# A change to a kernel

A Trainium2 kernel in raw Bass. Each change is traced through the code before it is run; then its result is given, and at the end why.

## The inputs

From the reference program:

~~~python
kernel_name = 'mk_adj_resnorm_d2_adj_r2_6ed1b0'
~~~

The reference program's inputs, by name, type and shape:

~~~text
x: float32 [8, 1024, 128]
adj: int32 [1024, 1024]
L0_gnn_W: float32 [128, 128]
L0_gnn_a: float32 [256, 1]
L1_gnn_wq: float32 [128, 128]
L1_gnn_bq: float32 [128]
L1_gnn_wk: float32 [128, 128]
L1_gnn_bk: float32 [128]
L1_gnn_wv: float32 [128, 128]
L1_gnn_bv: float32 [128]
L1_gnn_wo: float32 [128, 128]
L1_gnn_bo: float32 [128]
~~~

## The kernel

This version passes the check below. Parts that the changes do not touch are left out, as marked.

~~~python
import concourse.bass as bass
from concourse import mybir
from contextlib import ExitStack
F32 = mybir.dt.float32
BF16 = mybir.dt.bfloat16
F8 = mybir.dt.float8e4
F32R = mybir.dt.float32r
I32 = mybir.dt.int32
ACT = mybir.ActivationFunctionType
ALU = mybir.AluOpType
AX = mybir.AxisListType
B, N, F = 8, 1024, 128
H, D = 4, 32
P = 128
T = N // P
HALF = 512
NH = N // HALF
U = H * T
SQ = 32
EPS = 1e-5
SLOPE = 0.2
# ... lines 22 to 35 stand in the diff
class Chain:
    def __init__(self, engine, sem, start):
        self.engine, self.sem, self.at = engine, sem, start
    def __call__(self, instruction):
        instruction.then_inc(self.sem, 1)
# ... lines 41 to 44 left out
        self.before, self.total = {}, 0
# ... lines 46 to 49 left out
PREP0 = Steps("x_in*1 xT xT_out h h_out s2 s2_out")
NORM = " stats aggr eps pow norm store*1"
TILE0 = Steps("in*2 xT xT_out s1 s1_out z lrelu bias e max neg exp pT pT_out agg rec y" + NORM)
PREP1 = Steps("x_in*1 xT xT_out k k_out v v_out")
HEAD = Steps("s e max some neg exp pT pT_out agg least rec rec_some o")
TILE1 = Steps("in*2 xT xT_out q q_out bias " + " ".join(f"head{h}_{n}" for h in range(H) for n in HEAD.before)
              + " oT oT_out proj y bo" + NORM)
BATCH_STEPS = PREP0.total + T * TILE0.total + PREP1.total + T * TILE1.total
def build(nc, x, adj, W, a, wq, bq, wk, bk, wv, bv, wo, bo, ident_in, out):
    ctx = ExitStack()
    with ctx:
        def sb(name, shape, dt):
            return ctx.enter_context(nc.sbuf_tensor(name, shape, dt))
        def sem(name):
            return ctx.enter_context(nc.semaphore(name))
        ident = sb("ident", [P, P], F32)
        ident16 = sb("ident16", [P, P], BF16)
        ones16 = sb("ones16", [P, P], BF16)
        w_t = sb("w_t", [P, 5, P], F32)
        w_aug = sb("w_aug", [P, F + 2], F32)
        mean_of = sb("mean_of", [P, P], F32)
# ... lines 71 to 80 left out
        xnat = sb("xnat", [P, T, F], F32)
        xT = sb("xT", [P, N], F32)
        haug = sb("haug", [P, T, F + 1], F32)
        hsum = sb("hsum", [P, F], F32)
        hmean = sb("hmean", [P, F], F32)
        s12 = sb("s12", [P, T, 2], F32)
        e_s2 = sb("e_s2", [P, T], F32)
        e_s2s = sb("e_s2s", [P, T], F32)
        p0 = sb("p0", [P, T, N], F32)
        adj_in = p0[:, :, :].bitcast(I32)
        y0 = sb("y0", [P, T, F], F32)
        e_s1 = y0[:, :, :].rearrange("p t c -> p (t c)")
        rec0 = sb("rec0", [P, T], F32)
        x1 = sb("x1", [P, T, F], F32)
        x1T = xT
        x1_flat = x1[:, :, :].rearrange("p t c -> p (t c)")
        qk = sb("qk", [P, 4, N], F32R)
        q_st = sb("q_st", [P, H, N], F32R)
        k_st = sb("k_st", [P, H, N], F32R)
        v_nat = x1T[:, :].rearrange("p (t c) -> p t c", c=F)
# ... lines 101 to 114 left out
        y1 = sb("y1", [P, T, F], F32)
        y1_flat = y1[:, :, :].rearrange("p t c -> p (t c)")
        stats = sb("stats", [P, 2, T, 6], F32)
        lnw = sb("lnw", [P, 2, 6, T], F32)
# ... lines 119 to 125 left out
        col = sb("col", [P, 8], F32)
        ps_s = [ctx.enter_context(nc.psum_tensor(f"ps_s{i}", [P, N], F32)) for i in range(2)]
        ps_o = [ctx.enter_context(nc.psum_tensor(f"ps_o{i}", [P, HALF], F32)) for i in range(2)]
        ps_ac = ctx.enter_context(nc.psum_tensor("ps_ac", [P, HALF], F32))
        ps_b = ctx.enter_context(nc.psum_tensor("ps_b", [P, HALF], F32))
# ... lines 131 to 141 left out
        a_job = sem("a_job")
        a_evac = sem("a_evac")
        e_ready = sem("e_ready")
        hsum_ready = sem("hsum_ready")
        p0_raw = sem("p0_raw")
        p0_ready = sem("p0_ready")
        p0_by_dve = sem("p0_by_dve")
        y0_job = sem("y0_job")
        y0_evac = sem("y0_evac")
# ... lines 151 to 156 stand in the diff
        x1T_evac = sem("x1T_evac")
        qk_hi = sem("qk_hi")
        qk_lo = sem("qk_lo")
        v_evac = sem("v_evac")
        v_ready = sem("v_ready")
# ... lines 162 to 171 left out
        y1_evac = sem("y1_evac")
        out_ready = sem("out_ready")
# ... lines 174 to 177 left out
        s12_chain = sem("s12_chain")
# ... lines 179 to 182 left out
        out_v = out.rearrange("b (p t) f -> b p t f", t=T)
        g_adj, g_z, g_e = adj_in[:, 0, :], p0[:, 1, :], p0[:, 2, :]
        g_bias, g_p, g_pT = p0[:, 3, :], p0[:, 4, :], p0[:, 5, :]
        g_x, g_xT, g_qT, g_o = y1[:, 0, :], y1[:, 1, :], y1[:, 2, :], y1[:, 3, :]
        g_oT, g_y, g_wa2 = y1[:, 4, :], y1[:, 5, :], y1[:, 6, :]
        g_h, g_s2, g_kT, g_v = y0, x1_flat, num, v_nat
        block = ctx.enter_context(nc.Block())
        def mask_bank(nt):
            return ps_s[nt % 2][:, (nt // 2 % 2) * HALF:(nt // 2 % 2 + 1) * HALF].bitcast(BF16)
        def first_batch(b):
            return isinstance(b, int) and b == 0
        def last_batch(b):
# ... lines 195 to 202 stand in the diff
            return T * (b - 1) + tiles
        def unit(b, k):
            return b * U + k + 1
        def y1_count(b, j=0):
            return 1 + 2 * b + j
# ... lines 208 to 214 left out
        def _(sync):
            nc.sync.dma_start(ident[:, :], ident_in).then_inc(loaded, 16)
# ... lines 217 to 224 left out
            nc.sync.dma_start(xnat[:, :, :], x_v[0]).then_inc(x_loaded, 16)
# ... lines 226 to 228 left out
            def held(count):
                return count if isinstance(count, int) else sync.snap(count)
            def load_x(b):
                rows = x_v[held(b)]
                sync.wait_ge(x_lonely, held(T * b))
                nc.sync.dma_start(xnat[:, :, :], rows).then_inc(x_loaded, 16)
            def stack(b, h, wait_scores=True):
                rows = slice(h * D, (h + 1) * D)
                parts, used = held(2 * NH * (b + 1)), held(unit(b - 1, T * (h + 1) - 1))
                if h == 0:
                    sync.wait_ge(qk_lo, parts)
                if wait_scores:
                    sync.wait_ge(s_ready, used)
                for r in range(4):
                    at = slice(r * D, (r + 1) * D)
# ... lines 244 to 250 stand in the diff
                if more_b:
                    for h in range(H):
                        stack(b + 1, h)
                if more_x:
                    load_x(b + 3)
                store(b)
            def general_path():
                adj_t = adj.rearrange("(p t) m -> p t m", t=T)
                with sync.Fori(0, B) as b:
                    xb, ob = x_v[b], out_v[b]
                    sync.wait_ge(turn, 1 + b * BATCH_STEPS)
                    nc.sync.dma_start(xnat[:, :, :], xb).then_inc(turn, 16)
                    with sync.Fori(0, T) as t:
# ... lines 264 to 267 left out
                        nc.sync.dma_start(out_v[b, :, t, :], g_y).then_inc(turn, 16)
                    sync.wait_ge(turn, prep1(b))
                    nc.sync.dma_start(xnat[:, :, :], ob).then_inc(turn, 16)
                    with sync.Fori(0, T) as t:
                        sync.wait_ge(turn, tile1(b, t))
                        nc.sync.dma_start(g_adj, adj_t[:, t, :]).then_inc(turn, 16)
                        nc.sync.dma_start(g_x, out_v[b, :, t, :]).then_inc(turn, 16)
                        sync.wait_ge(turn, tile1(b, t) + TILE1.before["store"])
                        nc.sync.dma_start(out_v[b, :, t, :], g_y).then_inc(turn, 16)
                sync.wait_ge(turn, 1 + B * BATCH_STEPS)
# ... lines 278 to 286 left out
            sync.wait_ge(out_stored, 1 + 16 * B)
# ... lines 288 to 292 left out
        def _(pe):
            mm, tr = nc.tensor.matmul, nc.tensor.transpose
            def setup():
# ... lines 296 to 301 left out
                mm(ps_ac[:, 0:2], w_t[:, 0, :], a12[:, :], start=True, stop=True).then_inc(set_pe, 1)
            def setup_mask(nt):
                pe.wait_ge(set_dve, 2 + nt + 1)
                if nt >= 4:
                    pe.wait_ge(mask_ready, nt - 3)
                for mt in range(T):
                    last = tr(mask_bank(nt)[:, mt * P:(mt + 1) * P], adj01[:, nt, mt:N:T], ident16[:, :])
                last.then_inc(mask_job, 1)
            def setup_degrees():
                pe.wait_ge(mask_ready, T)
                for nt in range(T):
                    for mt in range(T):
                        last = mm(ps_s[1][:, nt:nt + 1], mask01[:, mt, nt * P:(nt + 1) * P],
                                  ones16[:, 0:1], start=mt == 0, stop=mt == T - 1)
                last.then_inc(degrees_job, 1)
            def setup_degree_rows():
                for c in range(NH):
                    for mt in range(T):
# ... lines 320 to 352 stand in the diff
                lo, hi = H_JOBS[j]
                if i < 2:
                    pe.wait_ge(p0_ready, masked_by_pool(b, T // 2 * (i + 1)))
                    if isinstance(b, int) and b < 2:
                        pe.wait_ge(p0_by_dve, T // 2 * b + T // 4 * (i + 1))
                if i == 0:
                    if bank_free is not None:
                        pe.wait_ge(v_evac, bank_free)
# ... lines 361 to 398 stand in the diff
                h, c, pair = k // T, k // GROUP % NH, k % GROUP
                if k % T == 0:
                    pe.wait_ge(stacked[h], 16 * 8 * (b + 1))
                if isinstance(b, int) and b == 0 and k < S_BUF:
# ... lines 403 to 406 left out
                for i in range(2):
                    t = 2 * pair + i
                    o = ps_s[k % S_BUF][:, i * HALF:(i + 1) * HALF]
                    mm(o, k_st[:, h, t * P:(t + 1) * P], q_st[:, h, c * HALF:(c + 1) * HALF], start=True, stop=False)
                    last = mm(o, masked_diag[:, :], mask_off[:, t, c * HALF:(c + 1) * HALF], start=False, stop=True)
                last.then_inc(s_ready, 1)
            def values(b, k):
# ... lines 414 to 416 left out
                if pair == 0 and not (isinstance(b, int) and b == 0 and g < 2):
                    pe.wait_ge(o_evac, G * b + g - 1)
                pe.wait_ge(p_ready, unit(b, k))
                for i in range(2):
                    for part in (p_hi, p_lo):
                        last = mm(ps_o[g % 2][:, :], vaug[:, h, 2 * pair + i, :],
                                  part[:, k % P_BUF, i * HALF:(i + 1) * HALF],
# ... lines 424 to 433 stand in the diff
                    t = 4 * j + i
                    last = mm(c_bank(b, j)[:, i * P:(i + 1) * P], oT[:, t * P:(t + 1) * P], w_t[:, 4, :],
                              start=True, stop=True)
                last.then_inc(c_job, 1)
            def body(b, now, stage_a, stage_b, after):
                first = isinstance(b, int) and b < 0
                for s in range(TURN, TURN + U):
                    k = s + 2
                    if now and k < U:
                        scores(b, k)
                    elif after and k >= U:
# ... lines 445 to 481 stand in the diff
            for c in range(NH):
                a_s1(0, c)
# ... lines 484 to 496 stand in the diff
            body(B - 2, True, False, True, True)
            body(B - 1, True, False, False, False)
            pe.wait_ge(end_chain, 4)
            mm(ps_b[0:1, 0:1], safe[:, 3:4], safe[:, 2:3], start=True, stop=True).then_inc(safe_sum, 1)
            def g_x_prep(steps, base):
                pe.wait_ge(turn, base + steps.before["xT"])
                for t in range(T):
                    last = tr(ps_s[0][:, t * P:(t + 1) * P], xnat[:, t, :], ident[:, :])
                last.then_inc(turn, 1)
            def g_tile_start(steps, base):
                pe.wait_ge(turn, base + steps.before["xT"])
                tr(ps_b[:, 0:P], g_x, ident[:, :]).then_inc(turn, 1)
            def g_rows(base, steps, name, rhs, width):
                pe.wait_ge(turn, base + steps.before[name + "pT"])
                for m in range(T):
                    last = tr(ps_s[1][:, m * P:(m + 1) * P], g_p[:, m * P:(m + 1) * P], ident[:, :])
                last.then_inc(turn, 1)
                pe.wait_ge(turn, base + steps.before[name + "agg"])
                for m in range(T):
                    last = mm(ps_b[:, 0:width], g_pT[:, m * P:(m + 1) * P], rhs(m), start=m == 0, stop=m == T - 1)
                last.then_inc(turn, 1)
            def general_path():
                with pe.Fori(0, B) as b:
# ... lines 520 to 532 left out
                    with pe.Fori(0, T) as t:
# ... lines 534 to 536 left out
                        mm(ps_b[:, 0:1], g_xT, w_aug[:, F:F + 1], start=True, stop=True).then_inc(turn, 1)
# ... lines 538 to 550 left out
                    with pe.Fori(0, T) as t:
# ... lines 552 to 554 left out
                        mm(ps_b[:, 0:P], w_t[:, 1, :], g_xT, start=True, stop=True).then_inc(turn, 1)
                        for h in range(H):
                            rows = slice(h * D, (h + 1) * D)
# ... lines 558 to 564 left out
                        tr(ps_b[:, 0:P], g_o, ident[:, :]).then_inc(turn, 1)
                        pe.wait_ge(turn, base + TILE1.before["proj"])
                        mm(ps_b[:, 0:P], g_oT, w_t[:, 4, :], start=True, stop=True).then_inc(turn, 1)
# ... lines 568 to 572 left out
        def _(act):
            def setup():
                act.wait_ge(set_pe, 1)
                nc.scalar.copy(w_t[:, 0:4, :], ps_b[:, :].rearrange("p (i o) -> p i o", o=P)).then_inc(set_act, 1)
                nc.scalar.copy(w_t[:, 4, :], ps_ac[:, 0:P]).then_inc(set_act, 1)
            def setup_mask(nt):
                act.wait_ge(mask_job, nt + 1)
                nc.scalar.activation(mask01[:, :, nt * P:(nt + 1) * P],
                                     mask_bank(nt).rearrange("p (m n) -> p m n", n=P),
                                     ACT.Identity, saturate=False).then_inc(mask_ready, 1)
            def a_xT(b, j):
# ... lines 584 to 597 stand in the diff
                act.wait_ge(a_evac, A_JOBS * b + 2 + len(H_JOBS))
                if not (isinstance(b, int) and b == 0):
                    act.wait_ge(p0_raw, T * b)
                nc.scalar.activation(e_s2[:, :], s12[:, :, 1], ACT.Exp)
                nc.scalar.activation(e_s2s[:, :], s12[:, :, 1], ACT.Exp, scale=SLOPE).then_inc(e_ready, 1)
            def a_s1(b, c):
# ... lines 604 to 629 stand in the diff
                if not (start and k < 2):
                    act.wait_ge(p_ready, unit(b, k - 2))
                nc.scalar.activation(pr[:, k % 2, :], ps_s[k % S_BUF][:, :], ACT.Exp, scale=float(D) ** -0.5)
                if not (start and k < P_BUF):
                    act.wait_ge(pv_done, unit(b, k - P_BUF))
                nc.scalar.activation(p_hi[:, k % P_BUF, :], ps_s[k % S_BUF][:, :], ACT.Exp,
                                     scale=float(D) ** -0.5).then_inc(p_hi_ready, 1)
            def group_out(b, g):
                h, c = g // NH, g % NH
                rows, cols = slice(h % 2 * 2 * D, (h % 2 + 1) * 2 * D), slice(c * HALF, (c + 1) * HALF)
                act.wait_ge(pv_done, unit(b, GROUP * (g + 1) - 1))
                if g % 4 == 0 and not (isinstance(b, int) and b == 0):
                    act.wait_ge(den_used, 2 * b - 1 + h // 2)
                nc.scalar.copy(low_den[rows, h // 2, cols], ps_o[g % 2][2 * D:4 * D, :]).then_inc(o_den, 1)
            def body(b, now, stage_a, stage_b, after):
                for s in range(TURN, TURN + U):
                    k = s + 1
                    if now and k < U:
                        exp_unit(b, k)
                    elif after and k >= U:
                        exp_unit(b + 1, k - U)
                    if s % GROUP == 1:
                        g = s // GROUP - 1
                        if now and g < G:
                            group_out(b, g)
                        elif after and g >= G:
                            group_out(b + 1, g - G)
                    if stage_a:
# ... lines 658 to 663 left out
                        if s == 14:
                            a_h(b + 2, 2)
                            a_exp(b + 2)
                        if s in (15, 16):
# ... lines 668 to 673 stand in the diff
                        if 19 <= s < 23:
                            b_qk(b + 1, s - 19)
                        if s in (25, 26, 27):
                            b_v(b + 1, s - 25)
# ... lines 678 to 682 left out
            for j in range(len(H_JOBS)):
# ... lines 684 to 686 left out
            for c in range(NH):
                a_s1(0, c)
                setup_mask(len(H_JOBS) + c)
            for nt in range(len(H_JOBS) + NH, T):
                setup_mask(nt)
            a_mean(0)
# ... lines 693 to 697 left out
            def g_step(steps, base, name, dst, src, **bias):
                act.wait_ge(turn, base + steps.before[name])
                if bias:
                    nc.scalar.activation(dst, src, ACT.Identity, **bias).then_inc(turn, 1)
                else:
                    nc.scalar.copy(dst, src).then_inc(turn, 1)
            def g_exp(steps, base, name, scale):
                act.wait_ge(turn, base + steps.before[name + "exp"])
                nc.scalar.activation(g_p, g_e, ACT.Exp, bias=col[:, 1:2], scale=scale,
                                     accum_out=col[:, 2:3]).then_inc(turn, 1)
# ... lines 708 to 734 left out
        def _(dve):
            v = nc.vector
            def setup():
# ... lines 738 to 741 left out
                v.memset(den_min[:, :], 1.0).then_inc(y1_evac, 1)
# ... lines 743 to 748 left out
                v.tensor_copy(ident16[:, :], ident[:, :]).then_inc(set_dve, 1)
                dve.wait_ge(set_pe, 2)
                v.tensor_copy(w_aug[:, F:F + 2], ps_ac[:, 0:2]).then_inc(set_dve, 1)
# ... lines 752 to 769 left out
            def mask_weights(b, t):
                dve.wait_ge(mask_ready, T)
                dve.wait_ge(p0_raw, T * b + t + 1)
                v.tensor_tensor(p0[:, t, :], p0[:, t, :], mask01[:, t, :], ALU.mult).then_inc(p0_by_dve, 1)
            def a_hsum(b):
                dve.wait_ge(a_evac, A_JOBS * b + 2 + len(H_JOBS))
                v.tensor_reduce(hsum[:, :], haug[:, :, 0:F].rearrange("p t c -> p c t"), AX.X,
                                ALU.add).then_inc(hsum_ready, 1)
            def a_guard(b):
                link = Chain(dve, s12_chain, 2 * b)
                link(v.tensor_tensor(s12_max[:, :, :], s12_max[:, :, :], s12[:, :, :], ALU.max))
                link(v.scalar_tensor_tensor(out=s12_max[:, :, :], in0=s12[:, :, :], scalar=-1.0,
                                            in1=s12_max[:, :, :], op0=ALU.mult, op1=ALU.max))
            def a_weights(b, t):
                if t == 0:
                    dve.wait_ge(a_evac, A_JOBS * (b + 1) - 1)
                    dve.wait_ge(e_ready, b + 1)
                v.tensor_scalar(p0[:, t, :], e_s1, e_s2[:, t:t + 1], e_s2s[:, t:t + 1],
                                ALU.mult, ALU.max).then_inc(p0_raw, 1)
            def a_lonely(b, t):
                if t == 0:
                    dve.wait_ge(a_evac, A_JOBS * (b + 1))
                    dve.wait_ge(p0_raw, T * (b + 1))
                v.scalar_tensor_tensor(out=y0[:, t, :], in0=hmean[:, :], scalar=lonely[:, t:t + 1],
# ... lines 794 to 800 stand in the diff
                link(v.reciprocal(rec0[:, lo:hi], rec0[:, lo:hi]))
                dve.wait_ge(x_lonely, T * b + hi)
                for i, t in enumerate(range(lo, hi)):
                    last = v.scalar_tensor_tensor(out=y0[:, t, :], in0=sums[:, i, 0:F], scalar=rec0[:, t:t + 1],
                                                  in1=y0[:, t, :], op0=ALU.mult, op1=ALU.add)
                last.then_inc(y0_evac, 1)
                dve.wait_ge(y0_evac, len(H_JOBS) * b + j + 1)
                for t in range(lo, hi):
                    last = v.bn_stats(stats[:, 0, t, :], y0[:, t, :])
                last.then_inc(stats_ready[0], 1)
            def ln_squares(b, layer):
                dve.wait_ge(stats_ready[layer], (len(H_JOBS), 2)[layer] * (b + 1))
                link = Chain(dve, ln_chain[layer], LN_LINKS * b)
                even, odd = stats[:, layer, :, 0:3], stats[:, layer, :, 3:6]
                w = lnw[:, layer]
                v.tensor_tensor(w[:, 0, :], even[:, :, 1], odd[:, :, 1], ALU.add)
                v.tensor_tensor(w[:, 2, :], even[:, :, 2], odd[:, :, 2], ALU.add)
                link(v.tensor_tensor(w[:, 1, :], even[:, :, 1], odd[:, :, 1], ALU.subtract))
                v.scalar_tensor_tensor(out=w[:, 3, :], in0=w[:, 1, :], scalar=0.25, in1=w[:, 1, :],
                                       op0=ALU.mult, op1=ALU.mult).then_inc(ln_chain[layer], 1)
            def ln_variance(b, layer):
# ... lines 822 to 859 stand in the diff
                v.tensor_tensor(p_lo[:, k % P_BUF, :], pr[:, k % 2, :], p_hi[:, k % P_BUF, :],
                                ALU.subtract).then_inc(p_ready, 1)
            def group_out(b, g):
                rows, cols = slice(g // NH * D, (g // NH + 1) * D), slice(g % NH * HALF, (g % NH + 1) * HALF)
                h = g // NH
                if g == 0 and not (isinstance(b, int) and b == 0):
                    dve.wait_ge(oT_ready, b)
                dve.wait_ge(o_den, G * b + g + 1)
                v.tensor_tensor(num[rows, cols], ps_o[g % 2][0:D, :], low_den[h % 2 * 2 * D:(h % 2 * 2 + 1) * D, h // 2, cols],
                                ALU.add).then_inc(o_evac, 1)
            def den_squares(b, i):
# ... lines 871 to 874 left out
                for h in range(2 * i, 2 * i + 2):
                    rows = slice((h % 2 * 2 + 1) * D, (h % 2 * 2 + 2) * D)
                    last = v.tensor_tensor(den_sq[h * D:(h + 1) * D, :], oT[rows, 0:N:SQ], lonely_sq[rows, :], ALU.add)
# ... lines 878 to 888 left out
            def batch_out(b):
                dve.wait_ge(o_evac, G * (b + 1))
                v.tensor_tensor(oT[:, :], num[:, :], oT[:, :], ALU.mult).then_inc(oT_ready, 1)
            def y1_rows(b, j):
# ... lines 893 to 897 left out
                v.tensor_tensor(y1[:, ts, :], c_bank(b, j)[:, :].rearrange("p (t c) -> p t c", c=F),
                                x1res[:, ts, :], ALU.add).then_inc(y1_evac, 1)
                dve.wait_ge(y1_evac, y1_count(b, j + 1))
# ... lines 901 to 903 left out
            def body(b, now, stage_a, stage_b, after):
                first = isinstance(b, int) and b < 0
                for s in range(TURN, TURN + U):
                    if now and s < U:
                        low_part(b, s)
                    elif after and s >= U:
                        low_part(b + 1, s - U)
                    if s % GROUP == 2:
                        g = s // GROUP - 1
                        if now and g < G:
                            group_out(b, g)
                        elif after and g >= G:
# ... lines 916 to 924 left out
                    if stage_b:
                        if s == 12:
                            ln_squares(b + 1, 0)
                        if s == 13:
# ... lines 929 to 951 stand in the diff
                            den_squares(b, 0)
                        if s == 35:
                            den_squares(b, 1)
                        if s == 36:
# ... lines 956 to 969 stand in the diff
            a_guard(0)
            for t in range(T):
                a_weights(0, t)
            for t in range(1, T, 2):
# ... lines 974 to 978 left out
            for j in range(len(H_JOBS)):
                y0_rows(0, j)
            body(-1, False, True, True, True)
            with dve.Fori(0, B - 2) as b:
                body(b, True, True, True, True)
            body(B - 2, True, False, True, True)
            body(B - 1, True, False, False, False)
# ... lines 986 to 995 left out
            v.tensor_scalar(general[0:1, 0:1], ps_b[0:1, 0:1], float(P), None, ALU.not_equal).then_inc(turn, 1)
# ... lines 997 to 1002 left out
            def g_norm(steps, base):
# ... lines 1004 to 1007 left out
                v.bn_aggr(col[:, 5:7], stats[:, 0, 0, :]).then_inc(turn, 1)
                g_step(steps, base, "eps")
                v.tensor_scalar(col[:, 7:8], col[:, 6:7], EPS, None, ALU.add).then_inc(turn, 1)
                g_step(steps, base, "norm")
                v.tensor_scalar(g_y, g_y, col[:, 5:6], col[:, 7:8], ALU.subtract, ALU.mult).then_inc(turn, 1)
            def g_max(steps, base, name, scale):
                g_step(steps, base, name + "max")
                v.tensor_reduce(col[:, 0:1], g_e, AX.X, ALU.max).then_inc(turn, 1)
                if name:
                    g_step(steps, base, name + "some")
                    v.tensor_scalar(col[:, 3:4], col[:, 0:1], 0.5 * MASKED, None, ALU.is_gt).then_inc(turn, 1)
                g_step(steps, base, name + "neg")
                if name:
                    v.scalar_tensor_tensor(out=col[:, 1:2], in0=col[:, 0:1], scalar=-scale, in1=col[:, 3:4],
                                           op0=ALU.mult, op1=ALU.mult).then_inc(turn, 1)
                else:
                    v.tensor_scalar(col[:, 1:2], col[:, 0:1], -scale, None, ALU.mult).then_inc(turn, 1)
            def g_layer0_tile(b, t):
                base = tile0(b, t)
                g_step(TILE0, base, "z")
                v.tensor_scalar(g_z, g_s2, col[:, 4:5], None, ALU.add).then_inc(turn, 1)
# ... lines 1029 to 1032 left out
                v.tensor_scalar(by_tile(g_bias), in_tiles(g_adj), 1.0, 1e9, ALU.subtract, ALU.mult).then_inc(turn, 1)
# ... lines 1034 to 1037 left out
                v.reciprocal(col[:, 2:3], col[:, 2:3]).then_inc(turn, 1)
                g_step(TILE0, base, "y")
                v.scalar_tensor_tensor(out=g_y, in0=ps_b[:, 0:F], scalar=col[:, 2:3], in1=g_x,
                                       op0=ALU.mult, op1=ALU.add).then_inc(turn, 1)
                g_norm(TILE0, base)
            def g_layer1_tile(b, t):
                base = tile1(b, t)
                g_step(TILE1, base, "bias")
                v.tensor_scalar(by_tile(g_bias), in_tiles(g_adj), 0.0, MASKED, ALU.is_equal, ALU.mult).then_inc(turn, 1)
                for h in range(H):
# ... lines 1048 to 1052 left out
                    v.tensor_scalar(col[:, 2:3], col[:, 2:3], 0.5, None, ALU.max).then_inc(turn, 1)
                    g_step(TILE1, base, name + "rec")
                    v.reciprocal(col[:, 2:3], col[:, 2:3]).then_inc(turn, 1)
                    g_step(TILE1, base, name + "rec_some")
                    v.tensor_tensor(col[:, 2:3], col[:, 2:3], col[:, 3:4], ALU.mult).then_inc(turn, 1)
                    g_step(TILE1, base, name + "o")
                    v.tensor_scalar(g_o[:, h * D:(h + 1) * D], ps_b[:, 0:D], col[:, 2:3], None,
                                    ALU.mult).then_inc(turn, 1)
                g_step(TILE1, base, "y")
                v.tensor_tensor(g_y, ps_b[:, 0:F], g_x, ALU.add).then_inc(turn, 1)
# ... lines 1063 to 1065 left out
            def general_path():
                dve.wait_ge(out_stored, 1 + 16 * B)
                v.tensor_scalar(g_wa2, ones16[:, :], w_aug[:, F + 1:F + 2], None, ALU.mult).then_inc(end_chain, 1)
                dve.wait_ge(end_chain, 5)
                with dve.Fori(0, B) as b:
# ... lines 1071 to 1073 left out
                    v.tensor_tensor(g_v[:, :, :], ps_s[0][:, :].rearrange("p (t c) -> p t c", c=F),
                                    bv_bc[:, :].unsqueeze(1).to_broadcast([P, T, F]), ALU.add).then_inc(turn, 1)
# ... lines 1076 to 1082 left out
        def _(pool):
            def weights(b, t):
                if isinstance(b, int) and b < 2:
# ... lines 1086 to 1088 left out
                pool.wait_ge(p0_raw, T * b + t + 1)
                nc.gpsimd.tensor_tensor(pool_wait[:, t:t + 1], half_neg[:, 0:1], half_neg[:, 0:1], ALU.mult)
                nc.gpsimd.tensor_tensor(p0[:, t, :], p0[:, t, :], mask01[:, t, :],
                                        ALU.mult).then_inc(p0_ready, 1)
            def rstd(b, layer):
# ... lines 1094 to 1099 stand in the diff
                    pool.wait_ge(y1_evac, y1_count(b))
                nc.gpsimd.tensor_tensor(x1res[:, :, :], x1[:, :, :],
                                        bo_bc[:, :].unsqueeze(1).to_broadcast([P, T, F]),
                                        ALU.add).then_inc(x1res_ready, 1)
            def v_low(b, h):
                pool.wait_ge(v_hi, H * b + h + 1)
                nc.gpsimd.tensor_tensor(vaug[:, h, :, 2 * D:3 * D], v_nat[:, :, h * D:(h + 1) * D],
                                        vaug[:, h, :, 0:D].bitcast(F32), ALU.subtract).then_inc(v_ready, 1)
            def body(b, now, stage_a, stage_b):
                if stage_b:
                    rstd(b + 1, 0)
                if stage_a:
                    for t in range(T):
                        weights(b + 2, t)
                if stage_b:
                    for h in range(H):
                        v_low(b + 1, h)
                if now:
# ... lines 1118 to 1127 left out
            def g_pow(steps, base):
                pool.wait_ge(turn, base + steps.before["pow"])
                nc.gpsimd.tensor_tensor(col[:, 7:8], col[:, 7:8], half_neg[:, 0:1], ALU.pow).then_inc(turn, 1)
# ... lines 1131 to 1155 left out
~~~

## The check

Each version is built for the chip and then run in the instruction-level simulator with its race detector on. The run must end, and the outputs must be finite and agree with the reference within bounds. A version can fail by a data race, a semaphore race, a deadlock, NaN or inf, wrong values, a read of memory that it has not written, or a refusal by the build. The simulator fills memory that was never written with NaN and refuses most reads of bytes that still belong to an earlier tile.

## Change 1, to the kernel above

~~~diff
--- before.py
+++ after.py
@@ -22,14 +22,16 @@
 MASKED = -1e30
 TURN = 12
 C_AT = 38
-B1_AT = [25 + i for i in range(13)] + [39, 41, 42]
+B1_AT = [25, 26, 27, 28, 29, 30, 32, 33, 34, 35, 36, 37, 39, 40, 41, 42]
+HSUM_AT = 16
 WEIGHTS_AT = {17: [0, 1], 18: [2], 19: [3], 20: [4], 21: [5], 23: [6], 24: [7]}
-LONELY_AT = {28: 0, 29: 2, 31: 4, 32: 6}
+LONELY_AT = {28: 0, 29: 2, 32: 4, 33: 6}
 S_BUF, P_BUF = 2, 4
 GROUP = 4
 G = U // GROUP
 H_JOBS = [(0, 3), (3, 6), (6, 8)]
-A_JOBS = 2 + len(H_JOBS) + NH + 1
+S1_JOB = 2 + len(H_JOBS)
+A_JOBS = S1_JOB + NH + 1
 LN_LINKS = 4
 S12_LIMIT = 32.0
 SUM_LIMIT = 2.0 ** -60
@@ -151,6 +153,7 @@
         stats_ready = [sem(f"stats_ready{i}") for i in range(2)]
         var_ready = [sem(f"var_ready{i}") for i in range(2)]
         rstd_ready = [sem(f"rstd_ready{i}") for i in range(2)]
+        shift_ready = sem("shift_ready")
         x1_ready = sem("x1_ready")
         x1res_ready = sem("x1res_ready")
         b_job = sem("b_job")
@@ -195,8 +198,12 @@
             return isinstance(b, int) and b == B - 1
         def c_bank(b, j):
             return ps_b if last_batch(b) and j == 1 else ps_ac
-        def b_bank(b, job):
-            return (ps_b, ps_o[0], ps_o[1])[job % 3] if first_batch(b) else ps_b
+        def a_bank(j):
+            return ps_ac if j % 2 == 0 or j == A_JOBS - 1 else ps_b
+        def b2_bank(j):
+            return (ps_b, ps_ac)[j % 2]
+        def y0_bank(b, j):
+            return (ps_b, ps_o[0], ps_o[1])[j] if first_batch(b) else ps_b
         def masked_by_pool(b, tiles):
             if isinstance(b, int) and b < 2:
                 return (b * T + tiles + 1) // 2
@@ -244,7 +251,7 @@
                     nc.sync.dma_start(q_st[at, h, :].bitcast(F32), qk[rows, r % 2, :].bitcast(F32)).then_inc(stacked[h], 16)
                     nc.sync.dma_start(k_st[at, h, :].bitcast(F32), qk[rows, 2 + r // 2, :].bitcast(F32)).then_inc(stacked[h], 16)
             def store(b):
-                rows, ready = out_v[held(b)], held(2 * (b + 1))
+                rows, ready = out_v[held(b)], held(b + 1)
                 sync.wait_ge(out_ready, ready)
                 nc.sync.dma_start(rows, y1[:, :, :]).then_inc(out_stored, 16)
             def body(b, more_x, more_b):
@@ -320,33 +327,42 @@
                         last = mm(ps_s[0][:, c * HALF:(c + 1) * HALF], ones16[:, :],
                                   mask01[:, mt, c * HALF:(c + 1) * HALF], start=mt == 0, stop=mt == T - 1)
                 last.then_inc(degrees_job, 1)
-            def a_start(b, j, c_before):
-                if j:
-                    pe.wait_ge(a_evac, A_JOBS * b + j)
-                elif c_before is not None:
-                    pe.wait_ge(y1_evac, y1_count(c_before))
-            def a_transpose(b, j, c_before):
-                a_start(b, j, c_before)
+            def a_start(b, j):
+                if j > 1:
+                    pe.wait_ge(a_evac, A_JOBS * b + j - 1)
+                elif j == 1 and not first_batch(b):
+                    pe.wait_ge(y0_evac, 1 if isinstance(b, int) and b == 1 else len(H_JOBS) * b)
+                elif j == 0 and not (isinstance(b, int) and b < 2):
+                    pe.wait_ge(y1_evac, y1_count(b - 2))
+            def a_transpose(b, j):
+                a_start(b, j)
                 if j == 0:
                     pe.wait_ge(x_loaded, 16 * (b + 1))
                 for i in range(4):
-                    last = tr(ps_ac[:, i * P:(i + 1) * P], xnat[:, 4 * j + i, :], ident[:, :])
+                    last = tr(a_bank(j)[:, i * P:(i + 1) * P], xnat[:, 4 * j + i, :], ident[:, :])
                 last.then_inc(a_job, 1)
             def a_h(b, j):
-                a_start(b, 2 + j, None)
+                a_start(b, 2 + j)
+                if j == 0:
+                    pe.wait_ge(a_evac, A_JOBS * b + 2)
                 for i, t in enumerate(range(*H_JOBS[j])):
-                    last = mm(ps_ac[:, i * (F + 2):(i + 1) * (F + 2)], xT[:, t * P:(t + 1) * P],
+                    last = mm(a_bank(2 + j)[:, i * (F + 2):(i + 1) * (F + 2)], xT[:, t * P:(t + 1) * P],
                               w_aug[:, :], start=True, stop=True)
                 last.then_inc(a_job, 1)
             def a_s1(b, c):
-                a_start(b, 2 + len(H_JOBS) + c, None)
+                a_start(b, S1_JOB + c)
+                pe.wait_ge(a_evac, A_JOBS * b + S1_JOB)
                 for i in range(4):
-                    last = tr(ps_ac[:, i * P:(i + 1) * P], s12[:, 4 * c + i, 0:1].to_broadcast([P, P]), ident[:, :])
+                    last = tr(a_bank(S1_JOB + c)[:, i * P:(i + 1) * P], s12[:, 4 * c + i, 0:1].to_broadcast([P, P]),
+                              ident[:, :])
                 last.then_inc(a_job, 1)
-            def a_mean(b):
-                a_start(b, A_JOBS - 1, None)
+            def a_mean(b, v_before):
+                a_start(b, A_JOBS - 1)
+                pe.wait_ge(a_evac, A_JOBS * (b + 1) - 1)
+                if v_before is not None:
+                    pe.wait_ge(v_evac, v_before)
                 pe.wait_ge(hsum_ready, b + 1)
-                mm(ps_ac[:, 0:F], mean_of[:, :], hsum[:, :], start=True, stop=True).then_inc(a_job, 1)
+                mm(a_bank(A_JOBS - 1)[:, 0:F], mean_of[:, :], hsum[:, :], start=True, stop=True).then_inc(a_job, 1)
             def b1_half(b, i, bank_free):
                 nt, half = i // 2, i % 2
                 j = [k for k, (lo, hi) in enumerate(H_JOBS) if lo <= nt < hi][0]
@@ -361,38 +377,30 @@
                 elif nt == lo and half == 0 and not first_batch(b):
                     pe.wait_ge(y0_evac, len(H_JOBS) * b + j)
                 for t in range(half * T // 2, (half + 1) * T // 2):
-                    last = mm(b_bank(b, j)[:, (nt - lo) * (F + 1):(nt - lo + 1) * (F + 1)], p0[:, t, nt * P:(nt + 1) * P],
+                    last = mm(y0_bank(b, j)[:, (nt - lo) * (F + 1):(nt - lo + 1) * (F + 1)], p0[:, t, nt * P:(nt + 1) * P],
                               haug[:, t, :], start=t == 0, stop=t == T - 1)
                 if nt == hi - 1 and half == 1:
                     last.then_inc(y0_job, 1)
-            def b_x1T(b, j, y0_free):
+            def b_x1T(b, j, a_before, y0_before):
                 pe.wait_ge(x1_ready, 2 * b + j + 1)
                 if j == 0:
-                    pe.wait_ge(y0_evac, y0_free)
-                elif not first_batch(b):
-                    pe.wait_ge(x1T_evac, 2 * b + j)
+                    pe.wait_ge(a_evac, a_before)
+                    pe.wait_ge(y0_evac, y0_before)
                 for i in range(4):
-                    last = tr(b_bank(b, j)[:, i * P:(i + 1) * P], x1[:, 4 * j + i, :], ident[:, :])
+                    last = tr(b2_bank(j)[:, i * P:(i + 1) * P], x1[:, 4 * j + i, :], ident[:, :])
                 last.then_inc(b_job, 1)
             def b_qk(b, j):
                 if j == 0:
                     pe.wait_ge(x1T_evac, 2 * (b + 1))
-                elif not first_batch(b):
-                    pe.wait_ge(qk_lo, 4 * b + j)
-                elif j == 3:
-                    pe.wait_ge(qk_lo, 1)
-                mm(b_bank(b, 2 + j)[:, :], w_t[:, 1 + j // NH, :], x1T[:, (j % NH) * HALF:(j % NH + 1) * HALF],
+                elif j > 1:
+                    pe.wait_ge(qk_lo, 4 * b + j - 1)
+                mm(b2_bank(2 + j)[:, :], w_t[:, 1 + j // NH, :], x1T[:, (j % NH) * HALF:(j % NH + 1) * HALF],
                    start=True, stop=True).then_inc(b_job, 1)
             def b_v(b, j):
-                if first_batch(b):
-                    pe.wait_ge(qk_lo, 2 + j)
-                elif j == 0:
-                    pe.wait_ge(qk_lo, 4 * (b + 1))
-                else:
-                    pe.wait_ge(v_evac, 2 * b + j)
+                pe.wait_ge(qk_lo, 4 * b + 3 + j)
                 for i in range(4):
                     t = 4 * j + i
-                    last = mm(b_bank(b, 6 + j)[:, i * P:(i + 1) * P], x1T[:, t * P:(t + 1) * P], w_t[:, 3, :],
+                    last = mm(b2_bank(6 + j)[:, i * P:(i + 1) * P], x1T[:, t * P:(t + 1) * P], w_t[:, 3, :],
                               start=True, stop=True)
                 last.then_inc(b_job, 1)
             def scores(b, k):
@@ -424,10 +432,11 @@
                                   start=pair == 0 and i == 0 and part is p_hi,
                                   stop=pair == GROUP - 1 and i == 1 and part is p_lo)
                 last.then_inc(pv_done, 1)
-            def c_project(b, j, a_before):
+            def c_project(b, j, a_before, v_before):
                 if j == 0:
                     pe.wait_ge(oT_ready, b + 1)
                     pe.wait_ge(a_evac, a_before)
+                    pe.wait_ge(v_evac, v_before)
                 elif not last_batch(b):
                     pe.wait_ge(y1_evac, y1_count(b, j))
                 for i in range(4):
@@ -445,37 +454,39 @@
                         scores(b + 1, k - U)
                     if stage_a:
                         if s == 12 and not first:
-                            a_transpose(b + 2, 0, b)
+                            a_transpose(b + 2, 0)
                         if s in (13, 14):
                             a_h(b + 2, 2 * (s - 13))
                         if s in (15, 16):
                             a_s1(b + 2, s - 15)
                         if s == 26:
-                            a_mean(b + 2)
+                            a_mean(b + 2, 2 * (b + 2))
                         if s in B1_AT:
                             b1_half(b + 2, B1_AT.index(s), 2 * (b + 2))
                     if stage_b:
                         if s in (17, 18):
-                            b_x1T(b + 1, s - 17, len(H_JOBS) * (b + 2))
+                            b_x1T(b + 1, s - 17, A_JOBS * (b + 3) - 1 if stage_a else A_JOBS * B,
+                                  len(H_JOBS) * (b + 2))
                         if 19 <= s < 23:
                             b_qk(b + 1, s - 19)
                         if s in (23, 24):
                             b_v(b + 1, s - 23)
                     if now and s in (C_AT, C_AT + 2):
-                        c_project(b, (s - C_AT) // 2, A_JOBS * (b + 3) if stage_a else A_JOBS * B)
+                        c_project(b, (s - C_AT) // 2, A_JOBS * (b + 3) if stage_a else A_JOBS * B,
+                                  2 * (b + 2) if stage_b else 2 * B)
                     if now and s <= U:
                         values(b, s - 1)
                     elif after and s > U:
                         values(b + 1, s - 1 - U)
                     if stage_a:
                         if s == 12 and not first:
-                            a_transpose(b + 2, 1, b)
+                            a_transpose(b + 2, 1)
                         if s == 13:
                             a_h(b + 2, 1)
             setup()
             pe.wait_ge(set_dve, 2)
             for j in range(2):
-                a_transpose(0, j, None)
+                a_transpose(0, j)
             for j in range(len(H_JOBS)):
                 a_h(0, j)
                 setup_mask(j)
@@ -484,13 +495,13 @@
                 setup_mask(len(H_JOBS) + c)
             for nt in range(len(H_JOBS) + NH, T):
                 setup_mask(nt)
-            a_mean(0)
+            a_mean(0, None)
             setup_degrees()
             setup_degree_rows()
             for i in range(2 * T):
                 b1_half(0, i, None)
                 if i in (11, 13):
-                    a_transpose(1, (i - 11) // 2, None)
+                    a_transpose(1, (i - 11) // 2)
             body(-1, False, True, True, True)
             with pe.Fori(0, B - 2) as b:
                 body(b, True, True, True, True)
@@ -584,14 +595,14 @@
                 act.wait_ge(a_job, A_JOBS * b + j + 1)
                 if j == 0 and not (isinstance(b, int) and b < 2):
                     act.wait_ge(v_ready, H * (b - 1))
-                nc.scalar.copy(xT[:, j * HALF:(j + 1) * HALF], ps_ac[:, :]).then_inc(a_evac, 1)
+                nc.scalar.copy(xT[:, j * HALF:(j + 1) * HALF], a_bank(j)[:, :]).then_inc(a_evac, 1)
             def a_h(b, j):
                 lo, hi = H_JOBS[j]
                 act.wait_ge(a_job, A_JOBS * b + 2 + j + 1)
                 if j == 0 and not (isinstance(b, int) and b == 0):
                     act.wait_ge(hsum_ready, b)
                     act.wait_ge(s12_chain, 2 * b)
-                src = ps_ac[:, 0:(hi - lo) * (F + 2)].rearrange("p (t c) -> p t c", c=F + 2)
+                src = a_bank(2 + j)[:, 0:(hi - lo) * (F + 2)].rearrange("p (t c) -> p t c", c=F + 2)
                 nc.scalar.copy(haug[:, lo:hi, 0:F], src[:, :, 0:F])
                 nc.scalar.copy(s12[:, lo:hi, :], src[:, :, F:F + 2]).then_inc(a_evac, 1)
             def a_exp(b):
@@ -604,26 +615,32 @@
                 act.wait_ge(a_job, A_JOBS * b + 2 + len(H_JOBS) + c + 1)
                 if not first_batch(b):
                     act.wait_ge(x1_ready, 2 * (b - 1) + c + 1)
-                nc.scalar.activation(e_s1[:, c * HALF:(c + 1) * HALF], ps_ac[:, :], ACT.Exp,
+                nc.scalar.activation(e_s1[:, c * HALF:(c + 1) * HALF], a_bank(S1_JOB + c)[:, :], ACT.Exp,
                                      scale=1.0 - SLOPE).then_inc(a_evac, 1)
             def a_mean(b):
                 act.wait_ge(a_job, A_JOBS * (b + 1))
                 nc.scalar.copy(hmean[:, :], ps_ac[:, 0:F]).then_inc(a_evac, 1)
             def b_x1T(b, j):
                 act.wait_ge(b_job, 8 * b + j + 1)
-                nc.scalar.copy(x1T[:, j * HALF:(j + 1) * HALF], b_bank(b, j)[:, :]).then_inc(x1T_evac, 1)
+                nc.scalar.copy(x1T[:, j * HALF:(j + 1) * HALF], b2_bank(j)[:, :]).then_inc(x1T_evac, 1)
             def b_qk(b, j):
                 act.wait_ge(b_job, 8 * b + 2 + j + 1)
                 if j == 0 and not (isinstance(b, int) and b == 0):
                     for h in range(H):
                         act.wait_ge(stacked[h], 16 * 8 * b)
-                nc.scalar.activation(qk[:, 2 * (j // NH), (j % NH) * HALF:(j % NH + 1) * HALF], b_bank(b, 2 + j)[:, :],
+                nc.scalar.activation(qk[:, 2 * (j // NH), (j % NH) * HALF:(j % NH + 1) * HALF], b2_bank(2 + j)[:, :],
                                      ACT.Identity, bias=(bq_col, bk_col)[j // NH][:, :]).then_inc(qk_hi, 1)
             def b_v(b, h):
                 act.wait_ge(v_evac, 2 * (b + 1))
                 if not (isinstance(b, int) and b == 0):
                     act.wait_ge(pv_done, unit(b - 1, T * (h + 1) - 1))
                 nc.scalar.copy(vaug[:, h, :, 0:D], v_nat[:, :, h * D:(h + 1) * D]).then_inc(v_hi, 1)
+            def out_rows(b):
+                act.wait_ge(shift_ready, b + 1)
+                for t in range(T):
+                    last = nc.scalar.activation(y1[:, t, :], y1[:, t, :], ACT.Identity,
+                                                bias=lnw[:, 1, 1, t:t + 1], scale=lnw[:, 1, 5, t:t + 1])
+                last.then_inc(out_ready, 1)
             def exp_unit(b, k):
                 start = isinstance(b, int) and b == 0
                 act.wait_ge(s_ready, unit(b, k))
@@ -668,6 +685,8 @@
                             a_s1(b + 2, s - 15)
                         if s == 26:
                             a_mean(b + 2)
+                    if now and s == TURN + U - 1:
+                        out_rows(b)
                     if stage_b:
                         if s in (17, 18):
                             b_x1T(b + 1, s - 17)
@@ -794,7 +813,7 @@
                                        in1=xnat[:, t, :], op0=ALU.mult, op1=ALU.add).then_inc(x_lonely, 1)
             def y0_rows(b, j):
                 lo, hi = H_JOBS[j]
-                sums = b_bank(b, j)[:, 0:(hi - lo) * (F + 1)].rearrange("p (t c) -> p t c", c=F + 1)
+                sums = y0_bank(b, j)[:, 0:(hi - lo) * (F + 1)].rearrange("p (t c) -> p t c", c=F + 1)
                 dve.wait_ge(y0_job, len(H_JOBS) * b + j + 1)
                 link = Chain(dve, rec_chain, 2 * (len(H_JOBS) * b + j))
                 link(v.tensor_tensor(rec0[:, lo:hi], sums[:, :, F], lonely[:, lo:hi], ALU.add))
@@ -822,38 +841,36 @@
                 link = Chain(dve, ln_chain[layer], LN_LINKS * b + 2)
                 w = lnw[:, layer]
                 dve.wait_ge(ln_chain[layer], LN_LINKS * b + 2)
-                v.tensor_scalar(w[:, 0, :], w[:, 0, :], 0.5, None, ALU.mult)
+                v.tensor_scalar(w[:, 0, :], w[:, 0, :], (0.5, -0.5)[layer], None, ALU.mult)
                 link(v.tensor_scalar(w[:, 3, :], w[:, 3, :], EPS, None, ALU.add))
                 v.scalar_tensor_tensor(out=w[:, 4, :], in0=w[:, 2, :], scalar=1.0 / F, in1=w[:, 3, :],
                                        op0=ALU.mult, op1=ALU.add).then_inc(var_ready[layer], 1)
                 dve.wait_ge(var_ready[layer], b + 1)
                 link(v.scalar_tensor_tensor(out=poison[:, :], in0=w[:, 4, :], scalar=0.0, in1=poison[:, :],
                                             op0=ALU.mult, op1=ALU.add))
-            def ln_apply(b, layer, j, src, dst):
-                dve.wait_ge(rstd_ready[layer], b + 1)
-                w = lnw[:, layer]
-                for t in range(4 * j, 4 * j + 4):
-                    last = v.tensor_scalar(dst[:, t, :], src[:, t, :], w[:, 0, t:t + 1], w[:, 5, t:t + 1],
-                                           ALU.subtract, ALU.mult)
-                return last
             def x1_rows(b, j):
                 if j == 0 and not (isinstance(b, int) and b == 0):
                     dve.wait_ge(x1res_ready, b)
-                ln_apply(b, 0, j, y0, x1).then_inc(x1_ready, 1)
+                dve.wait_ge(rstd_ready[0], b + 1)
+                w = lnw[:, 0]
+                for t in range(4 * j, 4 * j + 4):
+                    last = v.tensor_scalar(x1[:, t, :], y0[:, t, :], w[:, 0, t:t + 1], w[:, 5, t:t + 1],
+                                           ALU.subtract, ALU.mult)
+                last.then_inc(x1_ready, 1)
             def qk_low(b, j):
                 col = slice((j % NH) * HALF, (j % NH + 1) * HALF)
                 dve.wait_ge(qk_hi, 4 * b + j + 1)
                 if j == 0 and not (isinstance(b, int) and b == 0):
                     for h in range(H):
                         dve.wait_ge(stacked[h], 16 * 8 * b)
-                v.scalar_tensor_tensor(out=qk[:, 2 * (j // NH) + 1, col], in0=b_bank(b, 2 + j)[:, :],
+                v.scalar_tensor_tensor(out=qk[:, 2 * (j // NH) + 1, col], in0=b2_bank(2 + j)[:, :],
                                        scalar=(bq_col, bk_col)[j // NH][:, :], in1=qk[:, 2 * (j // NH), col],
                                        op0=ALU.add, op1=ALU.subtract).then_inc(qk_lo, 1)
             def v_rows(b, j):
                 dve.wait_ge(b_job, 8 * b + 6 + j + 1)
                 if j == 0 and not (isinstance(b, int) and b == 0):
                     dve.wait_ge(v_ready, H * b)
-                v.tensor_tensor(v_nat[:, 4 * j:4 * j + 4, :], b_bank(b, 6 + j)[:, :].rearrange("p (t c) -> p t c", c=F),
+                v.tensor_tensor(v_nat[:, 4 * j:4 * j + 4, :], b2_bank(6 + j)[:, :].rearrange("p (t c) -> p t c", c=F),
                                 bv_bc[:, :].unsqueeze(1).to_broadcast([P, 4, F]), ALU.add).then_inc(v_evac, 1)
             def low_part(b, k):
                 dve.wait_ge(p_hi_ready, unit(b, k))
@@ -929,23 +946,22 @@
                             ln_variance(b + 1, 0)
                         if s in (14, 15):
                             x1_rows(b + 1, s - 14)
-                        if 19 <= s < 23:
-                            qk_low(b + 1, s - 19)
-                        if s in (23, 24):
-                            v_rows(b + 1, s - 23)
+                        if 20 <= s < 24:
+                            qk_low(b + 1, s - 20)
+                        if s in (24, 25):
+                            v_rows(b + 1, s - 24)
                     if stage_a:
                         if s in WEIGHTS_AT and not first:
                             for t in WEIGHTS_AT[s]:
                                 a_weights(b + 2, t)
-                        if s == 24:
+                        if s == HSUM_AT:
                             a_guard(b + 2)
-                        if s == 25:
                             a_hsum(b + 2)
                         if s in LONELY_AT:
                             for t in range(LONELY_AT[s], LONELY_AT[s] + 2):
                                 a_lonely(b + 2, t)
                         for j, (_, hi) in enumerate(H_JOBS):
-                            if s == B1_AT[2 * hi - 1]:
+                            if s == B1_AT[2 * hi - 1] + 1:
                                 y0_rows(b + 2, j)
                     if now:
                         if s == 27:
@@ -956,14 +972,12 @@
                             den_reciprocals(b)
                         if s == 37:
                             batch_out(b)
-                        if s in (C_AT, C_AT + 2):
+                        if s in (C_AT + 1, C_AT + 3):
                             y1_rows(b, (s - C_AT) // 2)
-                        if s == C_AT + 2:
+                        if s == C_AT + 3:
                             ln_squares(b, 1)
-                        if s == C_AT + 3:
+                        if s == C_AT + 4:
                             ln_variance(b, 1)
-                        if s in (C_AT + 4, C_AT + 5):
-                            ln_apply(b, 1, s - C_AT - 4, y1, y1).then_inc(out_ready, 1)
             setup()
             setup_adj()
             a_hsum(0)
@@ -1094,6 +1108,10 @@
                 pool.wait_ge(var_ready[layer], b + 1)
                 nc.gpsimd.tensor_tensor(lnw[:, layer, 5, :], lnw[:, layer, 4, :], half_neg[:, :],
                                         ALU.pow).then_inc(rstd_ready[layer], 1)
+                if layer == 1:
+                    pool.wait_ge(rstd_ready[1], b + 1)
+                    nc.gpsimd.tensor_tensor(lnw[:, 1, 1, :], lnw[:, 1, 0, :], lnw[:, 1, 5, :],
+                                            ALU.mult).then_inc(shift_ready, 1)
             def residual(b):
                 pool.wait_ge(x1_ready, 2 * (b + 1))
                 if not (isinstance(b, int) and b == 0):
~~~

### Trace

1. The hunks in order.
- Constants: B1_AT skips 31 and 38; HSUM_AT = 16; LONELY_AT shifts; S1_JOB = 5; A_JOBS stays 5 + 2 + 1 = 8.
- New semaphore `shift_ready`.
- `b_bank` is split into `a_bank` (ps_ac for even j and j = 7, else ps_b), `b2_bank` (ps_b, ps_ac alternating) and `y0_bank`.
- `store` waits for `out_ready` b+1 instead of 2(b+1).
- PE: new waits in `a_start`, `a_transpose`, `a_h`, `a_s1`, `a_mean`, `b_x1T`, `b_qk`, `b_v`, `c_project`.
- PE body: new arguments, and `a_mean(0, None)`.
- ACT: bank names, and new `out_rows` at s = 43.
- DVE: sign of the layer 1 mean, `ln_apply` removed, and later slots for `qk_low`, `v_rows`, `y0_rows`, `y1_rows`; `a_hsum` and `a_guard` move to s = 16.
- Pool: a shift product for layer 1.

2. Layer norm algebra. `w[:,0]` in layer 1 becomes -0.5·(sum of even and odd means) = -mean. Pool writes `lnw[:,1,1]` = -mean·rstd after `rstd_ready[1]` reaches b+1. ACT computes rstd·y - mean·rstd. Slot 1 held the even-odd difference, read by the `w[:,3]` instruction of `ln_squares`, which increments `ln_chain`; `ln_variance` waits for LN_LINKS·b+2 before `var_ready`, so Pool's overwrite follows that read. Slot 0 is written before `link(...)`, and `var_ready` is raised by a later DVE instruction. The printed pattern relies on an increment of a later DVE instruction elsewhere (`w[:,0]`, `w[:,2]` before a link). The PSUM page states strict FIFO for VectorE, and an increment that fires at completion, so the later increment covers slot 0.

3. Next batch's write to slots 1, 0 and 5 of layer 1. Does `ln_squares(b+1,1)` overwrite `w[:,1]` while ACT still reads it in `out_rows(b)`? `out_rows(b)` is at ACT s = 43 of batch b. `y1_rows(b+1,0)` must wait for `out_stored` because it overwrites y1; its lines 893 to 897 are left out, but y1 being sent by the store forces such a wait in passing code. The store waits `out_ready` ≥ b+1, raised by the last activation, so the chain ACT, store, DVE orders slot reuse. Pool's slot 5 follows `var_ready`, which follows those DVE instructions. This closes.

4. `out_rows` reads y1. `shift_ready` descends from DVE's `stats_ready[1]`, whose bn_stats read y1 after `wait_ge(y1_evac, ...)`. The in-place ACT write is therefore after the DVE reads. `bias` and `scale` are [P,1] fp32 SBUF operands, legal for ACTIVATE. The ACT placement is s = 43, while DVE reaches `ln_variance` at s = 42. DVE at s = 42 needs `low_part(b+1, 10)`, which needs ACT `exp_unit` k = 43-32 = 11 at most, issued at ACT s = 42. Pool runs `rstd(b,1)` inside `if now`, after `rstd(b+1,0)`, weights and `v_low`, none of which needs ACT work later than s = 34. No cycle here.

5. A jobs: banks per j are 0 ac, 1 b, 2 ac, 3 b, 4 ac, 5 b, 6 ac, 7 ac. With j > 1 the PE waits for `a_evac` 8b + j-1, which means job j-2 evacuated, the same-bank predecessor. j = 7 waits 8(b+1)-1 = 8b+7, so job 6 is out. `a_h` j = 0 waits 8b+2, so both xT halves are written; the transposes for half 1 are needed by H_JOBS 1 onward, satisfied too. `a_s1` waits 8b+5, all s12 written. First batch: job 0 in ps_ac and job 1 in ps_b without waits. ps_ac previously carried w_t[:,4] and w_aug data and ps_b carried w_t[:,0:4] in setup. Are the setup readers closed? `ps_ac[:,0:2]` is written by `mm` and evacuated by DVE into w_aug with the `set_dve` increment; PE waits `set_dve` 2 before job 0. For ps_b, ACT copies `ps_b` on `set_pe` ≥ 1, raising `set_act` 1, then copies ps_ac. The a12 product is computed into ps_ac[:,0:2] on PE after lines 296 to 301, which presumably wait for `set_act` before overwriting ps_ac. `copy(w_t[:,4,:], ps_ac)` comes after the ps_b copy on ACT, and the product reads `w_t[:,0,:]`, itself filled by that ps_b copy, so a PE wait on it must exist. This closes.

6. b = 1 transposes, at i = 11 and 13 of batch 0's b1 run. Job 0 at b = 1 has no wait (b < 2): ps_ac was last job 7 of batch 0. That `a_mean(0)` evacuation by ACT: is it ordered before `tr(ps_ac)`? In the old code the j = 0 case with `c_before` None also took no wait. The order comes through b1_half or another wait: `a_lonely(0,0)` waits `a_evac` 8 on DVE, and `y0_rows(0,0)` waits `x_lonely`. `load_x(1)` in sync waits `x_lonely` 8, and job 0 waits `x_loaded` 32; `x_lonely` 8 follows `a_evac` 8. This orders it. Job 1 at b = 1 waits `y0_evac` ≥ 1, so ps_b's y0 job 0 is evacuated before the transpose at i = 13. y0 job 0 finishes at i = 5, hence no cycle.

7. Batch 1 job j = 3 and 5 in ps_b, from body(-1) at s = 13: predecessor job 1. Batch 0's b2 jobs begin at s = 17 in ps_b and ps_ac, with waits `a_evac` 8·(−1+3)−1 = 15 and `y0_evac` 3. 15 means batch 1 jobs 0 to 6 evacuated, so both banks are free. For body(B-2), stage_a false gives 8B, all jobs.

8. b2 jobs: 0 b, 1 ac, 2 b, 3 ac, 4 b, 5 ac, 6 b, 7 ac. j = 0 of qk waits `x1T_evac` 2(b+1); job 3 has the same cover. `b_qk` j = 2 waits `qk_lo` 4b+1, j = 3 waits 4b+2. `b_v` j = 0 waits 4b+3 (job 4 in ps_b), j = 1 waits 4b+4. Both `qk_hi` reading ACT and `qk_lo` reading DVE are done, as `qk_lo` follows `qk_hi`. PE issues `b_v` j = 1 at s = 24, needing qk_low j = 3 on DVE at s = 23, whose `low_part(b,23)` needs p_hi 23 on ACT at s = 22. No deadlock.

9. ps_b after v: `b1_half(b+2)` at s = 25 waits `v_evac` 2(b+2) through `bank_free`; for i = 0 it waits for batch b+1's v rows, at DVE s = 24 and 25. ps_ac: `a_mean` at s = 26 waits `v_evac` 2(b+2). c_project j = 0 in ps_ac waits `a_evac` 8(b+3) and `v_evac`. In body(-1), batch 1's mean waits `v_evac` 2, meaning batch 0's v. Correct.

10. y0 interplay: a weights step overwrites p0 for batch b+2 from s = 17, and e_s1 aliases y0. B1 end slots: index 5 is 30, 11 is 37, 15 is 42; y0_rows run at 31, 38, 43. LONELY tiles 0,1 at 28, 2,3 at 29, 4,5 at 32, 6,7 at 33. y0_rows j = 0 waits `x_lonely` T·b+3, met at 29, before 31. PE's j = 1 start (index 6, s = 32) waits `y0_evac` 3b+1, issued at DVE s = 31: met. Index 12, s = 39, waits DVE s = 38: met. `a_lonely` needs `a_evac` 8(b+1), ACT s = 26.

11. `a_hsum` at s = 16 waits `a_evac` 8b+5, from ACT s = 14 job 4. `a_guard` reads s12, covered only afterwards: in the body it is called before `a_hsum`, and its own lines contain no wait. Previously it stood at s = 24, after `a_weights` t = 0 at s = 17, which waited `a_evac` 8(b+1)−1. Now at s = 16 `a_guard(b+2)` precedes both `a_weights` and the wait in `a_hsum`.

12. Does any earlier DVE wait at s ≤ 16 order ACT's s12 write? ACT's `a_h(b+2,2)` stands at s = 14, after `exp_unit(b,15)` issued at that slot. DVE's `low_part(b,16)` at s = 16 waits `p_hi_ready` for unit 16, which ACT issues at s = 15, after the s = 14 `a_h`. ACT is FIFO, so its increment at s = 15 follows the s12 writes, in steps where `now` holds. In body(-1), however, `now` is False and `after` is True: `low_part` occurs only for s ≥ 32, so nothing at s = 12 to 15 waits for ACT's batch 1 `a_h`. There `ln_squares(0,0)`, `ln_variance(0,0)` and `x1_rows(0, ...)` wait on DVE and Pool semaphores; `x1_rows` depends on `rstd_ready[0]` ≥ 1, which needs y0 of batch 0, not `a_h(1)`. ACT's s12 writes for batch 1 need PE `a_h(1,j)` and are unordered with DVE `a_guard(1)`.

13. Could batch 1's `s12` be ordered otherwise? The body(-1) stage_a calls at s = 13 and 14 are `a_h(1,..)`; the first batch preamble handles only the transposes and, since `not first` guards `WEIGHTS_AT`, DVE's `a_weights(1,t)` are done elsewhere. "for t in range(T): a_weights(0, t)" is printed, and lines 974 to 978, between there and y0_rows(0), are left out. Where `a_weights(1, t)` runs is on those lines or 916 to 924. Nothing printed puts such a wait before s = 16. `a_s1(1,c)` on ACT waits `x1_ready` 1 and 2, so batch 1's weights cannot precede DVE's `x1_rows(0,1)` at s = 15; whether they stand before or after s = 16 is not shown.

14. The consequence in body(-1). `a_guard(1)` reads s12 on DVE with "link(v.tensor_tensor(s12_max..., s12..., ALU.max))". ACT writes the same bytes with "nc.scalar.copy(s12[:, lo:hi, :], ...)" and raises `a_evac` to 11, 12, 13. `Chain` waits only on `s12_chain`. The next instruction, `a_hsum(1)`, waits for `a_evac` 13, but it stands after the guard. The reverse direction is covered: ACT waits `s12_chain` 2b before the next batch's `a_h`.

15. Weighing. The bank rotation, the qk slots, the output norm on ACT and its slot reuse all close. The exposed place is the s12 read in `a_guard(1)`: steady batches are covered by `low_part(b,16)`, but in body(-1) no printed line orders it after ACT's batch 1 copies. The setup order is the other way, with `a_hsum(0)` before `a_guard(0)`. The forecast is a data race on s12, with left-out lines 916 to 924 as the only possible cover.

Verdict before the run: it fails with a data race (chance of passing: 36 in 100).

### Result

The version failed with a data race.

~~~text
RaceCondition: Single-core race (core 0)
READ(s12) without proper synchronization with prior op WRITE(s12) which is Activation instruction #27, but this READ is only synchronized with Activation instructions through #23.
Prior Instruction I-2446 : ACT TensorCopy out=[dt.float32@s12_set:[[16, 128], [1, 6]]] in=[dt.float32@ps_ac_set+128:[[512, 128], [130, 3], [1, 2]]]  update:S[a_evac]++1
Current Instruction I-3524 : DVE TensorTensor out=[dt.float32@s12_max_set:[[16, 128], [1, 16]]] in=[dt.float32@s12_max_set:[[16, 128], [1, 16]], dt.float32@s12_set:[[16, 128], [1, 16]]] op=AluOpType.max  update:S[s12_chain]++1
Prior Instruction Traceback:
  File 
~~~

## Trying a fix

Steps 11 to 14 found it. The READ of s12, DVE I-3524, is the guard's first max; the WRITE, ACT I-2446, is instruction #27, and DVE is synchronized only through #23. The wait in `a_hsum` must precede the guard. The printed message ends at its traceback.

~~~diff
--- before.py
+++ after.py
@@ -956,6 +956,6 @@
                                 a_weights(b + 2, t)
                         if s == HSUM_AT:
+                            a_hsum(b + 2)
                             a_guard(b + 2)
-                            a_hsum(b + 2)
                         if s in LONELY_AT:
                             for t in range(LONELY_AT[s], LONELY_AT[s] + 2):
~~~

`a_hsum(b + 2)` waits for all three `a_h` evacuations, and each of their increments sits on the s12 copy itself, so the guard behind it reads finished bytes, as in the setup. No wait or count is added, so no new deadlock arises. ACT still waits for `s12_chain` before overwriting s12. The remaining risk is a second fault the race hid, most likely in `out_rows` and its reuse of y1 and lnw, which rests partly on left-out lines. Chance of passing: 85 in 100.

The patched version passed the check.

The run confirms that the swap cures the race: `a_hsum` now puts its wait on `a_evac` in front of the guard on the DVE queue. The patch adds no wait and gives up only the guard's start ahead of that wait; both stay at `HSUM_AT`. That no wait is added does not by itself exclude a deadlock, since a moved wait can make one; here only the guard's increments of `s12_chain` now come behind that wait, and the printed ACT wait for them stands in the next batch's `a_h`. The second fault that the forecast feared in `out_rows` did not show in this run. The patched version was not run on a chip.

## Why change 1 failed

The rule, from the Trainium skill's architecture page, is that engines run in parallel and order only through semaphores. Before the change the guard stood at s = 24, after `qk_low(0, j)` at s = 19 to 22 had waited for `qk_hi`, which ACT raises after its `a_h(1, j)`. A chip could feed the guard stale or half-written `s12`; whether an output would change was not run.

The trace in hindsight. Steps 12 and 14 decided it: `body(-1)` has no `low_part` before s = 32, and the guard precedes the wait for 13. The failing run settles the doubt of step 13: the left-out lines hold no cover.

Step 11, "after `a_weights` t = 0 at s = 17", is not shown for `body(-1)`: there `not first` skips the printed call, and the place of batch 1's weights is left out. The printed cover of the old guard in that trip is `qk_low` at s = 19 to 22.

Step 1, "`b_bank` is split into `a_bank`": `b_bank` gave way to `b2_bank` and `y0_bank` only, while `a_bank` replaces the fixed `ps_ac`. Its list of new waits also names `a_transpose`, whose own lines gain none; they are in `a_start`.

Step 7, "j = 3 and 5 in ps_b, from body(-1) at s = 13: predecessor job 1": job 5 is `a_s1` at s = 15, and its predecessor in ps_b is job 3.

Steps 3, 4, 5 and 13 rested partly on left-out lines.

To carry over. When a read or a write is moved earlier in a software-pipelined loop, list the waits ahead of its new place in the prologue trip as well: the waits that cover it in steady trips may belong to work the prologue skips.
